# A change to a kernel

A Trainium2 kernel in raw Bass for eight cores. Each change is traced through the code before it is run; then its result is given, and at the end why.

## The inputs

From the reference program:

~~~python
kernel_name = 'mk_vit_tower_d2_tok_img768_r4_a6e4ff'
~~~

The reference program's inputs, by name, type and shape, before any split over the cores:

~~~text
x: float32 [32, 3, 96, 96]
L0_tok_W: float32 [192, 3, 16, 16]
L0_tok_b: float32 [192]
L0_attn_w_qkv: float32 [192, 576]
L0_attn_tab_vk: float32 [30, 16]
L0_attn_tab_hk: float32 [30, 16]
L0_attn_tab_vv: float32 [30, 16]
L0_attn_tab_hv: float32 [30, 16]
L0_attn_w_proj: float32 [192, 192]
L0_attn_b_proj: float32 [192]
L0_ffn_P: float32 [8, 192, 16]
L0_ffn_C: float32 [8, 64, 16]
L0_ffn_W1: float32 [8, 64, 16, 32]
L0_ffn_b1: float32 [8, 64, 32]
L0_ffn_W2: float32 [8, 64, 32, 16]
L0_ffn_b2: float32 [8, 64, 16]
L0_ffn_G1: float32 [128, 64]
L0_ffn_g1b: float32 [64]
L0_ffn_G2: float32 [64, 192]
L0_ffn_g2b: float32 [192]
L1_attn_norm_scale: float32 [192]
L1_attn_norm_bias: float32 [192]
L1_attn_W_attn: float32 [192, 576]
L1_attn_b_attn: float32 [576]
L1_attn_W_proj: float32 [192, 192]
L1_attn_b_proj: float32 [192]
L1_attn_sinks: float32 [12]
L1_attn_rezero: float32 [1]
L1_ffn_w_in: float32 [1024, 192]
L1_ffn_g_in: float32 [192]
L1_ffn_w_out: float32 [192, 512]
L1_ffn_g_out: float32 [512]
~~~

## The kernel

This version passes the check below. Parts that the changes do not touch are left out, as marked.

~~~python
import concourse.bass as bass
from concourse import mybir
from contextlib import ExitStack
F32, BF16 = mybir.dt.float32, mybir.dt.bfloat16
ACT, ALU, AX = mybir.ActivationFunctionType, mybir.AluOpType, mybir.AxisListType
CORES = 8
ALL_IMAGES, SIDE, PATCH = 32, 96, 16
IMAGES = ALL_IMAGES // CORES
GRID = SIDE // PATCH
TOK = GRID * GRID
NT = IMAGES * TOK
PER = 2
GROUPS = IMAGES // PER
GT = PER * TOK
E = 192
EC = E // 2
HEADS, HD = 12, 16
HP = 32
HG = HEADS // 4
QW = 64
NTW = (IMAGES - 1) * TOK + QW
PK = 3 * PATCH * PATCH // 128
ROWS, COLS = 7, 5
S_, R_, M_, H_, TOPK, G_ = 8, 16, 64, 32, 4, 64
CH = M_ * H_ // 128
UNITS = S_ * CH
HU = UNITS // 2
HELD = 48
W1_COLS = M_ * H_ + S_ * M_ * H_ // (S_ * R_)
FF = 512
LN_EPS, RMS_EPS, Q_EPS = 1e-5, 1e-6, 1e-5
NEG, TAKEN, SENTINEL = -1e30, -1e38, -3e38
ROUND = 1.5 * 2.0 ** 23
# ... lines 34 to 37 left out
MAIN, QUAD = 128, 32
LEFT = NT - MAIN
HALVES = 2
# ... lines 41 to 47 stand in the diff
    shape[axis] = n
    return ap.to_broadcast(shape)
def group(p):
    return slice(p * GT, (p + 1) * GT)
# ... lines 52 to 60 left out
KEY_SLOTS = ROWS + 1
class LayerNorm:
    def __init__(self, nc, tag, sem, sb, ps, banks, ident, eps, src, xnT, scale=None, bias=None):
        self.eps = eps
        self.nc, self.ps, self.banks, self.ident, self.src, self.xnT = nc, ps, banks, ident, src, xnT
        self.scale, self.bias = scale, bias
# ... lines 67 to 131 left out
class Attention:
    GROUP_COLS = 128
    TURNED = ((4, 5), (7, 6))
    SUMS = ((0, 1), (2, 3))
    def __init__(self, nc, tag, sem, sb, ps, ident, QT, KT, va, UT, start, rows, sinks=None):
        self.nc, self.ps, self.ident, self.QT, self.KT, self.va, self.UT = nc, ps, ident, QT, KT, va, UT
        self.start, self.sinks = start, sinks
        self.keys = TOK if sinks is None else TOK + 1
        self.probs = [sb(f"{tag}_probs{p}", [128, HEADS * QW]) for p in range(GROUPS)]
        self.pt = [sb(f"{tag}_probs_by_key{p}", [128, HEADS // 2, 128]) for p in range(GROUPS)]
        self.top, self.den = sb(f"{tag}_row_max", [128, GROUPS, HEADS]), sb(f"{tag}_row_sum", [128, GROUPS, HEADS])
# ... lines 143 to 148 stand in the diff
        self.turned_copied = [sem(f"{tag}_turned_copied{p}") for p in range(GROUPS)]
        self.sums_copied = [sem(f"{tag}_sums_copied{p}") for p in range(GROUPS)] if sinks is None else None
        self.n = 0
    def gpsimd(self, pool):
        for p in range(GROUPS):
            self.nc.gpsimd.memset(self.probs[p][:, :].rearrange("q (h x) -> q h x", x=QW)[:, :, self.keys:QW],
# ... lines 155 to 169 stand in the diff
            for bb in range(PER):
                at = g * NT + (p * PER + bb) * TOK
# ... lines 172 to 177 left out
    def turn(self, pe, p):
        pe.wait_ge(self.cleared, GROUPS)
        pe.wait_ge(self.exp_ready, p + 1)
        for n in range(HEADS // 2):
            pair = self.probs[p][:, n * 128:(n + 1) * 128]
            out = self.ps[:, self.TURNED[p][n // 4], n % 4 * 128:(n % 4 + 1) * 128]
            last = self.nc.tensor.transpose(out, pair, self.ident[:, :])
            if n == 3:
                last.then_inc(self.turned, 1)
        last.then_inc(self.turned, 1)
    def weighted_sums(self, pe, p):
        pe.wait_ge(self.shifted, GROUPS)
        pe.wait_ge(self.turned_copied[p], 2)
        for g in range(HG):
            for bb in range(PER):
                for j in range(4):
                    row, jj, quad = QW * (j % 2), j // 2, HP * out_quadrant(j)
                    at = g * GT + bb * TOK
                    out = self.ps[quad:quad + HP, self.SUMS[p][j % 2], at:at + TOK]
                    last = self.nc.tensor.matmul(out, self.va[row:row + TOK, p * PER + bb, 2 * g + jj, :],
                                                 self.pt[p][row:row + TOK, 2 * g + jj, QW * bb:QW * bb + TOK],
                                                 start=True, stop=True)
        last.then_inc(self.summed, 1)
    def spread_shares(self, pe, p, out):
        pe.wait_ge(self.share_ready, p + 1)
        queries = self.ident[:, :].rearrange("q (b x) -> q b x", x=QW)[:, :, 0:TOK]
        for g in range(HG):
            last = self.nc.tensor.matmul(images(out(g)), self.share[:, p, g, :, :].rearrange("q j d -> q (j d)"), queries,
                                         start=True, stop=True)
        last.then_inc(self.spread_done, 1)
    def by_head(self, ap):
        return ap.rearrange("q (j g) -> q j g", j=4)
    def scores_of(self, p):
        cols = p * self.GROUP_COLS
        return self.ps[:, 0:4, cols:cols + HG * self.keys].rearrange("q j (g k) -> q j g k", g=HG)
    def probs_of(self, p):
        return self.probs[p][:, :].rearrange("q (g j x) -> q j g x", j=4, g=HG)
    def shift(self, dve, p):
        nc, top = self.nc, self.top[:, p, :]
        dve.wait_ge(self.scored, GROUPS)
        nc.vector.reduce_max(self.by_head(top), self.scores_of(p), AX.X).then_inc(self.steps, 1)
        self.n += 1
        dve.wait_ge(self.steps, self.n)
        nc.vector.tensor_tensor(self.probs_of(p)[:, :, :, 0:self.keys], self.scores_of(p),
                                spread(self.by_head(top), 3, self.keys), ALU.subtract).then_inc(self.shifted, 1)
    def scalar_exp(self, act, p):
        act.wait_ge(self.shifted, p + 1)
        part = self.probs[p][:, :].rearrange("q (h x) -> q h x", x=QW)[:, :, 0:self.keys]
        self.nc.scalar.activation(part, part, ACT.Exp).then_inc(self.exp_ready, 1)
    def sum_up(self, dve, p):
        dve.wait_ge(self.exp_ready, p + 1)
        self.nc.vector.reduce_sum(self.by_head(self.den[:, p, :]), self.probs_of(p)[:, :, :, 0:self.keys], AX.X).then_inc(
            self.steps, 1)
        self.n += 1
        dve.wait_ge(self.steps, self.n)
        self.nc.vector.reciprocal(self.inverse[:, p, :].rearrange("q (g odd jj) -> q g jj odd", g=HG, odd=2),
                                  self.den[:, p, :].rearrange("q (jj odd g) -> q g jj odd", g=HG, odd=2)).then_inc(
            self.steps, 1)
        self.n += 1
        dve.wait_ge(self.steps, self.n)
        if self.sinks is not None:
            dve.wait_ge(self.cleared, GROUPS + 1)
        self.nc.vector.tensor_copy(self.share[:, p, :, :, 0:HD].rearrange("q g j d -> q (g j) d"),
                                   spread(self.inverse[:, p, :], 2, HD)).then_inc(self.share_ready, 1)
    def copy_turned(self, eng, copy, p, half):
        eng.wait_ge(self.turned, 2 * p + half + 1)
        first, last = 4 * half, (4, HEADS // 2)[half]
        copy(self.pt[p][:, first:last, :].rearrange("k n q -> k (n q)"),
             self.ps[:, self.TURNED[p][half], 0:(last - first) * 128]).then_inc(self.turned_copied[p], 1)
    def copy_sums(self, eng, copy, p, half):
        eng.wait_ge(self.summed, p + 1)
        rows = slice(64 * half, 64 * (half + 1))
        copy(self.UT[rows, :, group(p)], self.ps[rows, self.SUMS[p][half], 0:HG * GT].rearrange(
            "f (g q) -> f g q", g=HG)).then_inc(self.sums_copied[p], 1)
# ... lines 252 to 272 left out
X_LOADS = [(0, 1), (1, 2), (2, 4), (4, PK)]
EARLY_PACKS = ("w1", "qkv0", "places0", "keys0", "sums0")
def program(nc, ins, shapes, ins_types, out):
    with ExitStack() as ctx:
        def sem(name):
            return ctx.enter_context(nc.semaphore(name))
        def allocator(stack):
            return lambda name, shape, dt=F32: stack.enter_context(nc.sbuf_tensor(name, shape, dt))
        sb, opening, closing = allocator(ctx), ExitStack(), ExitStack()
        early, late = allocator(opening), allocator(closing)
        ps = ctx.enter_context(nc.psum_tensor("banks", [128, 8, 512], F32))
        held, tiles, loaded = {}, {}, {}
# ... lines 285 to 306 left out
        def await_pack(eng, pack):
            eng.wait_ge(loaded[pack], 16 * len(tiles[pack]))
# ... lines 309 to 311 left out
        ident = held["ident"]
        h0, h1, h2, h3 = (sb(f"h{k}", [GT, GROUPS, E]) for k in range(4))
        hb0, hb1, hb2 = (sb(f"h{k}_and_bias", [GT, GROUPS, E]) for k in range(3))
# ... lines 315 to 327 stand in the diff
        zT, z_rest = sb("zT", [128, MAIN + QUAD]), sb("z_rest", [128, NT])
# ... lines 329 to 336 left out
        marked_ready, e_exp, weighed = sem("scores_marked_ready"), sem("expert_exp_ready"), sem("experts_weighed")
        best_centred, best_exp_ready = sem("best_centred"), sem("best_exp_ready")
        share_steps, e_shared = sem("share_steps"), sem("expert_exp_shared")
        wt_turned, w_totalled = sem("weights_turned"), sem("w_totalled")
        wt_copied = [sem(f"weights_copied{h}") for h in range(HALVES)]
# ... lines 342 to 352 left out
        xnT0 = early("xnT0", [EC, 2, NTW])
# ... lines 354 to 360 stand in the diff
        q0_classed, q0_ready = sem("q0_classed"), sem("q0_ready")
        q0_by_column, q0_halved = sem("q0_by_column"), sem("q0_halved")
        o0_classed, o0_ready, out0_done = sem("o0_classed"), sem("o0_ready"), sem("out0_product")
        h1_ready, h2_ready, h3_ready = sem("h1_ready"), sem("h2_ready"), sem("h3_ready")
# ... lines 365 to 367 left out
        attn0 = Attention(nc, "a0", sem, early, ps, ident, QT0, KT0, va0, UT0, None, HD)
        opening.close()
        ctx.enter_context(closing)
        W = M_ + TOPK
        sc, marked = late("expert_scores", [128, HALVES, VH, W]), late("scores_marked", [128, HALVES, VH, W])
        best, wanted = late("best", [128, HALVES, VH, 8]), late("wanted", [128, HALVES, VH, 8])
        ex, best_exp = late("expert_exp", [128, HALVES, VH, M_]), late("best_exp", [128, HALVES, VH, TOPK])
        total = late("exp_total", [128, HALVES, VH])
        xnT2 = late("xnT2_and_ones", [EC + 1, 2, NTW])
# ... lines 377 to 386 stand in the diff
        q1_ready, k1_parts, k1_folded, k1_ready, v1_ready = (sem("q1_ready"), sem("k1_parts"), sem("k1_folded"),
                                                             sem("k1_ready"), sem("v1_ready"))
# ... lines 389 to 412 left out
        def head_columns(bank, rows=128):
            return ps[0:rows, bank, 0:HG * NT]
# ... lines 415 to 430 left out
        def weights_of(i):
# ... lines 432 to 439 stand in the diff
            n = len(heads) * NT
# ... lines 441 to 449 stand in the diff
        HALF = HH * M_
# ... lines 451 to 457 stand in the diff
            lo, hi = X_LOADS[k]
            eng.dma_start(emb[:, lo:hi, :], ins["emb"][:, lo:hi, :]).then_inc(emb_loaded[k], 16)
        with nc.Block() as block:
# ... lines 461 to 487 left out
            def _(pe):
# ... lines 489 to 514 left out
                for bank, w, done in ((4, "wq0", q0_done), (5, "wk0", k0_done)):
                    wide = held[w].shape[3]
                    for g in range(HG):
                        for a in range(2):
                            for first_row in range(0, 128, wide):
                                last = nc.tensor.matmul(ps[first_row:first_row + wide, bank, g * NT:(g + 1) * NT],
# ... lines 521 to 539 stand in the diff
                cols, to = position_classes(base[:, :]), [position_classes(head_columns(bank)) for bank in (6, 7)]
# ... lines 541 to 551 left out
                pe.wait_ge(q0_ready, 1)
# ... lines 553 to 582 stand in the diff
                await_pack(pe, "choice")
# ... lines 584 to 601 left out
                    last.then_inc(e_scored, 1)
# ... lines 603 to 616 stand in the diff
                    for qq in range(0, S_ // 2, 2):
# ... lines 618 to 631 left out
                def first(i):
                    if i == 1:
                        pe.wait_ge(z_copied, 2)
                    if i >= 3:
                        pe.wait_ge(mult_done, i - 2)
                    to, _ = by_bank(i)
                    for n, u in enumerate(sextet(i)):
                        half, c, j = unit(u)
                        s = HH * half + j
                        last = nc.tensor.matmul(to[:, n // 3, n % 3 * NT:(n % 3 + 1) * NT],
                                                w_stack[:, s, c * 128:(c + 1) * 128], z_stack[:, s, :], start=True,
                                                stop=True)
                    last.then_inc(h_done, 1)
                def second(k):
# ... lines 646 to 652 stand in the diff
                                             wt[0:M_, 2 * HH * half + j, :], start=half == 0, stop=False,
                                             skip_group_check=True)
                    pe.wait_ge(mult_done, (4 * k + 3) // 6 + 1)
                    for u in range(4 * k, 4 * k + 4):
                        j = unit(u)[2]
                        last = nc.tensor.matmul(to[HP * j:HP * j + R_, :], held["W2"][:, u * R_:(u + 1) * R_],
# ... lines 659 to 669 stand in the diff
                for i in range(SEXTETS):
# ... lines 671 to 674 left out
                    if i == TURN_AT + 1:
                        pe.wait_ge(wt_copied[1], 1)
# ... lines 677 to 685 stand in the diff
                pe.wait_ge(comb_ready, 1)
# ... lines 687 to 690 left out
                pe.wait_ge(gated_ready, 1)
# ... lines 692 to 731 stand in the diff
                for p in range(GROUPS):
                    pe.wait_ge(x_quantised, p + 1)
                    for a in range(2):
# ... lines 735 to 741 stand in the diff
                        for a in range(2):
# ... lines 743 to 750 left out
                for p in range(GROUPS):
                    pe.wait_ge(y_quantised, p + 1)
                    for a in range(4):
                        last = nc.tensor.transpose(bank_bf16(128, 2 + p, 4 * GT)[:, a * GT:(a + 1) * GT],
# ... lines 755 to 760 stand in the diff
                    last.then_inc(down_done, 1)
            @block.scalar
            def _(act):
# ... lines 764 to 773 left out
                nc.scalar.mul(base[:, :], head_columns(4), HD ** -0.5).then_inc(base_ready, 1)
# ... lines 775 to 796 stand in the diff
                    norm1.scalar(act, p)
# ... lines 798 to 813 left out
                for i in range(SEXTETS):
# ... lines 815 to 820 left out
                    if i == TURN_AT + 3:
                        act.wait_ge(wt_turned, 2)
                        copy_weights(nc.scalar.copy, 1, range(HH - 1), range(2))
# ... lines 824 to 838 stand in the diff
                preload(ACT.Sqrt, 2)
                await_pack(act, "attention1")
# ... lines 841 to 854 stand in the diff
                preload(ACT.Sqrt, 4)
                for p in range(GROUPS):
                    act.wait_ge(f_measured, 2 * p + 2)
# ... lines 858 to 863 stand in the diff
                def silu(p):
# ... lines 865 to 886 left out
            def _(dve):
# ... lines 888 to 901 left out
                for p in range(GROUPS):
                    dve.wait_ge(q0_halved, p + 1)
                    nc.vector.tensor_tensor(q_of_group(QT0[:, :], p), q_of_group(QT0[:, :], p),
                                            q_of_group(head_columns(6), p), ALU.add).then_inc(q0_ready, 1)
                attn0.shift(dve, 0)
# ... lines 907 to 920 stand in the diff
                    nc.vector.tensor_tensor(h1[:, p, :], ps[0:GT, 1 + p, 0:E], hb0[:, p, :], ALU.add).then_inc(h1_ready, 1)
# ... lines 922 to 950 left out
                def shares(h):
                    dve.wait_ge(best_exp_ready, h + 1)
                    nc.vector.reduce_sum(total[:, h, :], best_exp[:, h, :, :], AX.X).then_inc(share_steps, 1)
                    dve.wait_ge(share_steps, 2 * h + 1)
                    nc.vector.reciprocal(total[:, h, :], total[:, h, :]).then_inc(share_steps, 1)
# ... lines 956 to 963 stand in the diff
# ... lines 964 to 966 left out
# ... lines 967 to 994 stand in the diff
# ... lines 995 to 1035 left out
                def shared_out(p):
                    dve.wait_ge(attn1.summed, p + 1)
                    dve.wait_ge(share1_ready, p + 1)
                    for half in range(2):
                        rows = slice(64 * half, 64 * (half + 1))
# ... lines 1041 to 1052 stand in the diff
                    attended_again(p)
# ... lines 1054 to 1077 left out
                dve.wait_ge(f_rooted, GROUPS)
# ... lines 1079 to 1085 stand in the diff
                    dve.wait_ge(silu_ready, p + 1)
# ... lines 1087 to 1107 left out
                for p in range(GROUPS):
                    dve.wait_ge(down_done, p + 1)
                    nc.vector.scalar_tensor_tensor(res[:, p, :], ps[0:GT, p, 0:E], y_dq[:, p:p + 1], h3[:, p, :],
                                                   ALU.mult, ALU.add).then_inc(res_ready, 1)
            @block.gpsimd
# ... lines 1113 to 1119 stand in the diff
                    nc.gpsimd.tensor_tensor(dst[:, :, :], src[:, :, :], spread(bias, 1, GROUPS), ALU.add).then_inc(
# ... lines 1121 to 1163 left out
                attn1.gpsimd(pool)
# ... lines 1165 to 1178 stand in the diff
                nc.gpsimd.tensor_tensor(yg[:, 0, :], y[:, 0, :], held["gb_out"][0:GT, :], ALU.mult).then_inc(y0_gained, 1)
def laid_out(x, x_own, np, bf16):
# ... lines 1181 to 1185 left out
    tok_w = a["L0_tok_W"].reshape(E, PK, 128).transpose(1, 2, 0)
# ... lines 1187 to 1193 stand in the diff
        return w.reshape(2, EC, -1).transpose(1, 0, 2)
# ... lines 1195 to 1236 left out
    keys, halves = classes(a["L0_attn_tab_vk"], a["L0_attn_tab_hk"], False), z(2, 64, KEY_SLOTS, 4, HP)
# ... lines 1238 to 1264 left out
        for odd in range(2):
# ... lines 1266 to 1331 left out
    for core in range(CORES):
# ... lines 1333 to 1343 left out
~~~

## The check

Each version is built for the chip and then run in the instruction-level simulator with its race detector on. The run must end, and the outputs must be finite and agree with the reference within bounds. A version can fail by a data race, a semaphore race, a deadlock, NaN or inf, wrong values, a read of memory that it has not written, or a refusal by the build. The simulator fills memory that was never written with NaN and refuses most reads of bytes that still belong to an earlier tile.

## Change 1, to the kernel above

~~~diff
--- before.py
+++ after.py
@@ -41,7 +41,7 @@
 HH = S_ // HALVES
 VH = HH + 1
 W1_CHUNKS = 4
-W_CHUNKS, W_CHUNK, W_FROM, W_AT, TURN_AT = 4, 512, 6, 18, 4
+W_PIECES, W_WITH, W_AT, TURN_AT = ((0, 0, 1024), (0, 1024, 2048), (1, 0, 768)), (3, 4, 6), 9, 4
 def spread(ap, axis, n):
     ap = ap.unsqueeze(axis)
     shape = list(ap.shape)
@@ -143,6 +143,7 @@
         self.inverse = sb(f"{tag}_sums_inverse", [128, GROUPS, HEADS])
         self.share, self.share_ready = sb(f"{tag}_share", [128, GROUPS, HG, 4, rows]), sem(f"{tag}_share")
         self.spread_done = sem(f"{tag}_shares_spread")
+        self.masked, self.sunk = (sem(f"{tag}_masked"), sem(f"{tag}_sinks_set")) if sinks is not None else (None, None)
         self.cleared, self.scored, self.shifted = sem(f"{tag}_cleared"), sem(f"{tag}_scored"), sem(f"{tag}_shifted")
         self.steps, self.exp_ready = sem(f"{tag}_softmax_steps"), sem(f"{tag}_exp")
         self.turned, self.summed = sem(f"{tag}_turned"), sem(f"{tag}_summed")
@@ -155,15 +156,18 @@
                                   0.0).then_inc(self.cleared, 1)
         if self.sinks is not None:
             self.nc.gpsimd.memset(self.share[:, :, :, :, HD:], 0.0).then_inc(self.cleared, 1)
-    def start_scores(self, pe):
-        ident, mask, ones = self.start
+    def mask(self, pe):
+        ident, mask = self.start
         for j in range(4):
             to = self.ps[:, j, 0:GROUPS * self.GROUP_COLS].rearrange("q (p x) -> q p x", p=GROUPS)
-            self.nc.tensor.matmul(to[:, :, 0:HG * self.keys], ident, spread(mask, 1, GROUPS), start=True, stop=False,
-                                  skip_group_check=True)
-            self.nc.tensor.matmul(to[:, :, TOK:HG * self.keys:self.keys], ones,
-                                  spread(self.sinks[0:1, j * HG:(j + 1) * HG], 1, GROUPS), start=False, stop=False,
-                                  skip_group_check=True)
+            last = self.nc.tensor.matmul(to[:, :, 0:HG * self.keys], ident, spread(mask, 1, GROUPS), start=True,
+                                         stop=False, skip_group_check=True)
+        last.then_inc(self.masked, 1)
+    def set_sinks(self, act):
+        act.wait_ge(self.masked, 1)
+        sinks = self.sinks[:, :].rearrange("q (j g) -> q j g", j=4)
+        for p in range(GROUPS):
+            self.nc.scalar.copy(self.scores_of(p)[:, :, :, TOK], sinks).then_inc(self.sunk, 1)
     def scores(self, pe, p):
         cols = p * self.GROUP_COLS
         for g in range(HG):
@@ -315,13 +319,14 @@
         biases_added = sem("biases_added")
         scaled_bias, scaled_bias_ready = sb("bp1_times_rezero", [GT, E]), sem("bp1_times_rezero_ready")
         w_q = [sb("w_in_rounded", [EC, 2, 2 * FF], BF16), sb("w_out_rounded", [128, 4, E], BF16)]
-        w_sums, all_ones = sb("w_sums", [128, 2, W_CHUNKS]), sb("all_ones", [128, 128])
-        w_total, w_step, w_inv = sb("w_totals", [128, 2]), sb("w_steps", [128, 2]), sb("w_inverse", [128, 2])
+        w_sums, all_ones = sb("w_sums", [128, len(W_PIECES)]), sb("all_ones", [128, 128])
+        w_step, w_inv = sb("w_steps", [128, 2]), sb("w_inverse", [128, 2])
         w_unit = sb("w_units", [128, 2])
         sums_cleared, w_measured = sem("w_sums_cleared"), sem("w_measured")
-        w_scaled, w_rounded = sem("w_scaled"), sem("w_rounded")
+        w_scaled, w_clipped, w_rounded = sem("w_scaled"), sem("w_clipped"), sem("w_rounded")
         zeros, zeros_ready = sb("zeros", [128, 512], BF16), sem("zeros_ready")
         act_junk = sb("act_junk", [1, 9])
+        w_twice = sb("weights_twice", [128, HALVES, VH, 2, M_])
         w_stack = sb("w1_parts_by_row", [STACK, S_, M_ * H_], BF16)
         w1_cut, w1_stacked = sem("w1_cut"), sem("w1_parts_stacked")
         xnT1 = sb("xnT1", [EC, 2, NT])
@@ -354,7 +359,7 @@
         base, QT0, KT0 = early("q0_scaled", [128, HG * NT]), early("QT0", [128, HG * NT]), early("KT0", [128, HG * NT])
         va0, va0_started = early("va0", [128, IMAGES, HEADS // 2, HP]), sem("va0_started")
         UT0, OT0 = early("UT0", [128, HG, NT]), early("OT0", [HEADS // HG * HD, HG, NT])
-        share0, share0_ready = early("share0", [HEADS // HG * HD, HG, NT]), sem("share0_ready")
+        share0, share0_ready = early("share0", [HEADS // HG * HD, GROUPS, HG * GT]), sem("share0_ready")
         pads0, pads1 = sem("pads0_cleared"), sem("pads1_cleared")
         q0_done, k0_done, v0_done = sem("q0_product"), sem("k0_product"), sem("v0_product")
         base_ready, k0_ready, v0_ready = sem("q0_scaled"), sem("k0_ready"), sem("v0_ready")
@@ -377,10 +382,10 @@
         QT1, KT1 = late("QT1", [128, HG * NT]), late("KT1", [128, HG * NT])
         k1_roped = late("k1_roped_parts", [128, HG * NT])
         va1 = late("va1", [128, IMAGES, HEADS // 2, HP])
-        norm2 = LayerNorm(nc, "ln2", sem, late, ps, (3, 4), ident, held["eps"][0:GT, 0:1], h2, xnT2[:, :, 0:NT], held["norm_scale"],
+        norm2 = LayerNorm(nc, "ln2", sem, late, ps, (5, 6), ident, held["eps"][0:GT, 0:1], h2, xnT2[:, :, 0:NT], held["norm_scale"],
                           held["norm_bias"])
         attn1 = Attention(nc, "a1", sem, late, ps, ident, QT1, KT1, va1, None,
-                          (held["identb"][:, :], held["mask1"][:, :], all_ones[0:1, :]), HP, held["sinks"])
+                          (held["identb"][:, :], held["mask1"][:, :]), HP, held["sinks"])
         hiding = ExitStack()
         hidden = allocator(hiding)("hidden", [128, HELD * NT])
         q1_done, k1_done, v1_done = sem("q1_product"), sem("k1_product"), sem("v1_product")
@@ -432,8 +437,10 @@
             half, _, j = unit(6 * i)
             at = half * 2 * HH + (HH if unit(sextet(i)[-1])[0] != half else j)
             return wt[:, at:at + len(sextet(i)), :]
+        def place_of_turned(h, j):
+            return ((6, j * NT), (7, HALVES * NT), (6, 0))[0 if j < HH - 1 else 1 + h]
         def turned_weights(h, j):
-            bank, at = ((6, j * NT), (7, HALVES * NT), (6, 0))[0 if j < HH - 1 else 1 + h]
+            bank, at = place_of_turned(h, j)
             return ps[:, bank, at:at + NT]
         def copy_weights(copy, h, heads, reps):
             own = wt[:, 2 * HH * h:2 * HH * (h + 1), :].rearrange("p (r j) t -> p r (j t)", r=2)
@@ -441,9 +448,8 @@
             src = turned_weights(h, heads[0]) if n == NT else ps[:, 6, 0:n]
             copy(own[:, reps[0]:reps[-1] + 1, heads[0] * NT:heads[0] * NT + n],
                  spread(src, 1, len(reps))).then_inc(wt_copied[h], 1)
-        WEIGHT_CHUNKS = [(k, c) for k, n in enumerate((2 * 2 * FF, 4 * E)) for c in range(-(-n // W_CHUNK))]
-        def weight_totals():
-            return ps[:, 6, 512 - 2 * W_CHUNKS:512]
+        def weight_total(k):
+            return ps[:, 6, 510 + k:511 + k]
         def stay_warm(n, bank):
             for _ in range(n):
                 nc.tensor.matmul(ps[:, bank, :], zeros[:, 0:128], zeros[:, :], start=True, stop=True)
@@ -451,7 +457,7 @@
         SBANK = (6, 7)
         def preload(function, column):
             nc.scalar.activation(act_junk[0:1, column:column + 1], zeros[0:1, 0:1], function)
-        VBANK = 6
+        VBANK0, VBANK1 = 6, 7
         def bank_bf16(rows, bank, width):
             return ps[0:rows, bank, :].bitcast(BF16)[:, 0:width]
         def load_x(eng, k):
@@ -521,19 +527,21 @@
                                                         held[w][:, a, g, :], xnT0[:, a, 0:NT], start=a == 0, stop=a == 1,
                                                         skip_group_check=True)
                     last.then_inc(done, 1)
-                def values(xnT, step, w, done):
-                    for b in range(IMAGES):
+                def values(xnT, step, w, bank, done, of):
+                    for b in of:
                         for odd in range(2):
                             for a in range(2):
                                 last = nc.tensor.matmul(
-                                    ps[QW * odd:QW * (odd + 1), VBANK, b * EC:(b + 1) * EC], xnT[:, a, b * step:b * step + QW],
+                                    ps[QW * odd:QW * (odd + 1), bank, b * EC:(b + 1) * EC], xnT[:, a, b * step:b * step + QW],
                                     w[:, a, odd * EC:(odd + 1) * EC], start=a == 0, stop=a == 1)
                     last.then_inc(done, 1)
-                def by_classes(matrices, src, bank, done):
+                def by_classes(matrices, src, bank, done, meanwhile):
                     out = head_columns(bank, matrices.shape[2])
                     for n, (cols, to) in enumerate(zip(position_classes(src), position_classes(out))):
                         last = nc.tensor.matmul(to, matrices[:, n, :], cols, start=n == 0, stop=n == CLASSES - 1,
                                                 skip_group_check=True)
+                        if n == ROWS - 1:
+                            meanwhile()
                     last.then_inc(done, 1)
                 await_pack(pe, "keys0")
                 pe.wait_ge(base_ready, 1)
@@ -553,30 +561,28 @@
                 attn0.scores(pe, 0)
                 pe.wait_ge(q0_ready, 2)
                 attn0.scores(pe, 1)
-                values(xnT0, TOK, held["wv0"], v0_done)
-                stay_warm(3, 7)
-                pe.wait_ge(attn0.shifted, 1)
-                stay_warm(3, 7)
+                values(xnT0, TOK, held["wv0"], VBANK0, v0_done, range(IMAGES))
+                stay_warm(2, 7)
+                attn0.turn(pe, 0)
+                stay_warm(1, 7)
                 pe.wait_ge(v0_ready, 1)
-                attn0.turn(pe, 0)
                 attn0.turn(pe, 1)
-                pe.wait_ge(attn0.shifted, GROUPS)
-                stay_warm(2, 1)
-                for p in range(GROUPS):
-                    attn0.weighted_sums(pe, p)
-                    stay_warm(2, (4, 7)[p])
-                for p in range(GROUPS):
-                    attn0.spread_shares(pe, p, lambda g: ps[0:4 * HD, 4, g * NT + p * GT:g * NT + (p + 1) * GT])
+                attn0.weighted_sums(pe, 0)
+                stay_warm(1, 2)
+                attn0.weighted_sums(pe, 1)
+                shares_to = lambda p: lambda g: ps[0:4 * HD, 4 + p, g * GT:(g + 1) * GT]
+                attn0.spread_shares(pe, 0, shares_to(0))
                 await_pack(pe, "sums0")
                 for p in range(GROUPS):
                     attn0.await_sums(pe, p)
-                by_classes(held["value_classes"], UT0[:, :, :].rearrange("p g t -> p (g t)"), 0, o0_classed)
+                by_classes(held["value_classes"], UT0[:, :, :].rearrange("p g t -> p (g t)"), 0, o0_classed,
+                           lambda: attn0.spread_shares(pe, 1, shares_to(1)))
                 def project_out(p, w, src, done):
                     for g in range(HG):
                         last = nc.tensor.matmul(ps[0:GT, 1 + p, 0:E], src[:, g, group(p)], w[:, g, :], start=g == 0,
                                                 stop=g == HG - 1)
                     last.then_inc(done, 1)
-                stay_warm(2, 5)
+                stay_warm(2, 7)
                 for p in range(GROUPS):
                     pe.wait_ge(o0_ready, p + 1)
                     project_out(p, held["wp0"], OT0, out0_done)
@@ -603,14 +609,15 @@
                 def turn_weights(h, heads):
                     pe.wait_ge(weighed, h + 1)
                     for j in heads:
-                        for k in range(2):
-                            nc.tensor.matmul(turned_weights(h, j)[M_ * k:M_ * (k + 1), 0:MAIN], ex[:, h, j, :],
-                                             ident[:, :], start=True, stop=True)
-                    for k in range(2):
-                        rows = slice(M_ * k, M_ * (k + 1))
-                        for j in heads:
-                            last = nc.tensor.matmul(turned_weights(h, j)[rows, MAIN:NT], ex[:, h, HH, :],
-                                                    ident[:, QUAD * j:QUAD * j + LEFT], start=True, stop=True)
+                        nc.tensor.transpose(turned_weights(h, j)[:, 0:MAIN], w_twice[:, h, j, :, :].rearrange(
+                            "t k m -> t (k m)"), ident[:, :])
+                    of_rest = ident[:, :].rearrange("t (j x) -> t j x", x=QUAD)
+                    for run in (heads[:HH - 1], heads[HH - 1:]):
+                        if run:
+                            bank, at = place_of_turned(h, run[0])
+                            to = ps[:, bank, at:at + len(run) * NT].rearrange("m (j t) -> m j t", t=NT)
+                            last = nc.tensor.matmul(to[:, :, MAIN:NT], w_twice[:, h, HH, :, :].rearrange("t k m -> t (k m)"),
+                                                    of_rest[:, run[0]:run[-1] + 1, 0:LEFT], start=True, stop=True)
                     last.then_inc(wt_turned, 1)
                 for n in range(3):
                     pe.wait_ge(z_cut, (1, 3, 4)[n])
@@ -646,7 +653,7 @@
                     half, c, _ = unit(4 * k)
                     to = ps[:, 7, half * NT:(half + 1) * NT]
                     if c == 0:
-                        pe.wait_ge(wt_copied[half], 3 - half)
+                        pe.wait_ge(wt_copied[half], 2)
                         for j in range(HH):
                             s = HH * half + j
                             nc.tensor.matmul(to[HP * j:HP * (j + 1), :], held["b2"][:, s * HP:(s + 1) * HP],
@@ -659,11 +666,12 @@
                                                 hidden[:, at_unit(u):at_unit(u) + NT], start=False,
                                                 stop=u % HU >= HU - 4, skip_group_check=True)
                     last.then_inc(y_done, 1)
-                for i in range(3):
+                for i in range(2):
                     first(i)
-                pe.wait_ge(share_steps, 2)
-                stay_warm(5, 6)
+                stay_warm(3, 4)
                 turn_weights(0, range(HH))
+                stay_warm(4, 4)
+                first(2)
                 await_pack(pe, "experts")
                 await_pack(pe, "w2")
                 quartets = 0
@@ -677,9 +685,11 @@
                         turn_weights(1, range(HH - 1, HH))
                     if i == W_AT:
                         pe.wait_ge(wt_copied[1], 2)
-                        pe.wait_ge(w_measured, len(WEIGHT_CHUNKS))
-                        nc.tensor.matmul(weight_totals(), all_ones[:, :], w_sums[:, :, :].rearrange("p k c -> p (k c)"),
-                                         start=True, stop=True).then_inc(w_totalled, 1)
+                        pe.wait_ge(w_measured, len(W_PIECES))
+                        for n, (k, _, _) in enumerate(W_PIECES):
+                            last = nc.tensor.matmul(weight_total(k), all_ones[:, :], w_sums[:, n:n + 1], start=n == 0,
+                                                    stop=n > 0, skip_group_check=True)
+                        last.then_inc(w_totalled, 1)
                     while quartets < UNITS // 4 and 4 * quartets + 3 <= sextet(i)[-1]:
                         second(quartets)
                         quartets += 1
@@ -692,40 +702,49 @@
                 for p in range(GROUPS):
                     nc.tensor.matmul(ps[0:GT, 1 + p, 0:E], gated[:, group(p)], held["G2"][:, :], start=True,
                                      stop=True).then_inc(g2_done, 1)
-                stay_warm(11, 7)
+                stay_warm(4, 7)
+                pe.wait_ge(h2_ready, GROUPS)
+                await_pack(pe, "attention1")
+                attn1.mask(pe)
+                stay_warm(5, 7)
                 for p in range(GROUPS):
                     norm2.tensor(pe, p)
-                await_pack(pe, "attention1")
                 pe.wait_ge(pads1, 2)
                 norm2.await_tokens(pe)
-                for bank, w, done in ((5, "wk1", k1_done), (6, "wq1", q1_done)):
-                    for g in range(HG):
-                        for a in range(2):
-                            last = nc.tensor.matmul(ps[:, bank, g * NT:(g + 1) * NT], held[w][:, a, g, :],
-                                                    xnT2[:, a, 0:NT], start=a == 0, stop=a == 1)
-                    last.then_inc(done, 1)
+                def heads_of(w, bank, g):
+                    for a in range(2):
+                        last = nc.tensor.matmul(ps[:, bank, g * NT:(g + 1) * NT], held[w][:, a, g, :], xnT2[:, a, 0:NT],
+                                                start=a == 0, stop=a == 1)
+                    return last
+                for g in range(HG):
+                    last = heads_of("wk1", 5, g)
+                last.then_inc(k1_done, 1)
+                for g in range(HG - 1):
+                    heads_of("wq1", 6, g)
                 pe.wait_ge(k1_parts, 1)
                 nc.tensor.matmul(head_columns(4), held["fold"][:, :], k1_roped[:, :], start=True, stop=True).then_inc(
                     k1_folded, 1)
-                attn1.start_scores(pe)
-                stay_warm(1, 7)
+                heads_of("wq1", 6, HG - 1).then_inc(q1_done, 1)
+                values(xnT2, TOK, held["wv1"], VBANK1, v1_done, range(PER))
+                pe.wait_ge(attn1.sunk, GROUPS)
                 pe.wait_ge(q1_ready, 1)
                 pe.wait_ge(k1_ready, 1)
                 attn1.scores(pe, 0)
                 attn1.scores(pe, 1)
-                values(xnT2, TOK, held["wv1"], v1_done)
-                pe.wait_ge(attn1.shifted, 1)
-                stay_warm(3, 7)
+                values(xnT2, TOK, held["wv1"], VBANK1, v1_done, range(PER, IMAGES))
+                stay_warm(3, 5)
                 attn1.turn(pe, 0)
-                stay_warm(2, 7)
+                stay_warm(1, 6)
                 pe.wait_ge(v1_ready, 1)
+                attn1.turn(pe, 1)
+                shares_to = lambda p: lambda g: ps[:, 4 + p, g * GT:(g + 1) * GT]
+                pe.wait_ge(attn1.turned_copied[0], 2)
+                attn1.spread_shares(pe, 0, shares_to(0))
                 attn1.weighted_sums(pe, 0)
-                attn1.turn(pe, 1)
-                for p in range(GROUPS):
-                    attn1.spread_shares(pe, p, lambda g: ps[:, 4 + p, g * GT:(g + 1) * GT])
+                attn1.spread_shares(pe, 1, shares_to(1))
                 attn1.weighted_sums(pe, 1)
                 for p in range(GROUPS):
-                    stay_warm(2, 7)
+                    stay_warm((0, 2)[p], 7)
                     pe.wait_ge(o1_ready, 2 * p + 2)
                     project_out(p, held["wp1"], OT1, out1_done)
                 stay_warm(18, 7)
@@ -735,7 +754,7 @@
                         last = nc.tensor.transpose(bank_bf16(EC, 2 + p, 2 * GT)[:, a * GT:(a + 1) * GT],
                                                    xq[:, p, a * EC:(a + 1) * EC], held["identb"][0:GT, 0:GT])
                     last.then_inc(x_turned, 1)
-                pe.wait_ge(w_rounded, 6)
+                pe.wait_ge(w_rounded, 1)
                 for p in range(GROUPS):
                     pe.wait_ge(x_copied, p + 1)
                     for n in (1, 0):
@@ -755,6 +774,7 @@
                                                    yq[:, p, a * 128:(a + 1) * 128], held["identb"][0:GT, 0:GT])
                     last.then_inc(y_turned, 1)
                     pe.wait_ge(y_copied, p + 1)
+                    pe.wait_ge(w_rounded, 2)
                     for a in range(4):
                         last = nc.tensor.matmul(ps[0:GT, p, 0:E], yqT[p][:, a * GT:(a + 1) * GT], w_q[1][:, a, :],
                                                 start=a == 0, stop=a == 3)
@@ -775,22 +795,23 @@
                 act.wait_ge(q0_by_column, 1)
                 for p in range(GROUPS):
                     nc.scalar.copy(q_of_group(QT0[:, :], p), q_of_group(head_columns(7), p)).then_inc(q0_halved, 1)
-                def copy_values(va, done, ready):
-                    act.wait_ge(done, 1)
-                    nc.scalar.copy(va[:, :, :, 0:HD], ps[:, VBANK, 0:IMAGES * EC].rearrange(
+                def copy_values(va, bank, done, times, ready):
+                    act.wait_ge(done, times)
+                    nc.scalar.copy(va[:, :, :, 0:HD], ps[:, bank, 0:IMAGES * EC].rearrange(
                         "k (b h d) -> k b h d", b=IMAGES, d=HD)).then_inc(ready, 1)
+                attn0.scalar_exp(act, 0)
                 act.wait_ge(va0_started, 1)
-                copy_values(va0, v0_done, v0_ready)
-                attn0.scalar_exp(act, 0)
+                copy_values(va0, VBANK0, v0_done, 1, v0_ready)
                 attn0.scalar_exp(act, 1)
                 attn0.copy_turned(act, nc.scalar.copy, 0, 1)
+                attn0.copy_turned(act, nc.scalar.copy, 1, 0)
                 attn0.copy_turned(act, nc.scalar.copy, 1, 1)
-                attn0.copy_sums(act, nc.scalar.copy, 0, 0)
-                attn0.copy_sums(act, nc.scalar.copy, 0, 1)
-                attn0.copy_sums(act, nc.scalar.copy, 1, 0)
-                act.wait_ge(attn0.spread_done, GROUPS)
-                nc.scalar.copy(share0[:, :, :].rearrange("f g t -> f (g t)"), head_columns(4)[0:4 * HD, :]).then_inc(
-                    share0_ready, 1)
+                for p in range(GROUPS):
+                    for half in range(2):
+                        attn0.copy_sums(act, nc.scalar.copy, p, half)
+                for p in range(GROUPS):
+                    act.wait_ge(attn0.spread_done, p + 1)
+                    nc.scalar.copy(share0[:, p, :], ps[0:4 * HD, 4 + p, 0:HG * GT]).then_inc(share0_ready, 1)
                 preload(ACT.Sqrt, 7)
                 norm1.scalar_roots(act)
                 for p in range(GROUPS):
@@ -824,15 +845,14 @@
                     if i == TURN_AT + 4:
                         act.wait_ge(wt_turned, 3)
                         copy_weights(nc.scalar.copy, 1, range(HH - 1, HH), range(2))
-                    if i == W_FROM:
+                    if i == W_WITH[0]:
                         await_pack(act, "ffn")
                         act.wait_ge(sums_cleared, 2)
-                    if i >= W_FROM and (i - W_FROM) % 2 == 0 and (i - W_FROM) // 2 < len(WEIGHT_CHUNKS):
-                        k, c = WEIGHT_CHUNKS[(i - W_FROM) // 2]
-                        flat = held[("w_in", "w_out")[k]].rearrange("p a n -> p (a n)")
-                        cols = slice(c * W_CHUNK, min((c + 1) * W_CHUNK, flat.shape[1]))
-                        nc.scalar.activation(w_q[k][:, :, :].rearrange("p a n -> p (a n)")[:, cols], flat[:, cols], ACT.Abs,
-                                             accum_out=w_sums[0:flat.shape[0], k, c:c + 1]).then_inc(w_measured, 1)
+                    if i in W_WITH:
+                        n = W_WITH.index(i)
+                        k, lo, hi = W_PIECES[n]
+                        w, to = (ap[:].rearrange("p a n -> p (a n)")[:, lo:hi] for ap in (held[("w_in", "w_out")[k]], w_q[k]))
+                        nc.scalar.activation(to, w, ACT.Abs, accum_out=w_sums[0:w.shape[0], n:n + 1]).then_inc(w_measured, 1)
                 act.wait_ge(g1_done, 1)
                 nc.scalar.activation(gated[:, :], ps[0:G_, 0, 0:NT], ACT.Gelu_apprx_tanh,
                                      bias=held["g1b"]).then_inc(gated_ready, 1)
@@ -841,14 +861,22 @@
                 act.wait_ge(pads1, 2)
                 norm2.scalar_roots(act)
                 norm2.scalar(act, 0)
+                attn1.set_sinks(act)
+                def round_weights(k):
+                    act.wait_ge(w_clipped, 2 * k + 2)
+                    w = held[("w_in", "w_out")[k]]
+                    nc.scalar.activation(w_q[k][:], w, ACT.Identity, bias=held["eps"][0:w.shape[0], 3:4]).then_inc(
+                        w_rounded, 1)
+                round_weights(0)
                 act.wait_ge(k1_folded, 1)
                 nc.scalar.copy(KT1[:, :], head_columns(4)).then_inc(k1_ready, 1)
                 preload(ACT.Exp, 3)
                 attn1.scalar_exp(act, 0)
-                copy_values(va1, v1_done, v1_ready)
-                attn1.copy_turned(act, nc.scalar.copy, 0, 0)
+                copy_values(va1, VBANK1, v1_done, 2, v1_ready)
                 attn1.scalar_exp(act, 1)
-                attn1.copy_turned(act, nc.scalar.copy, 1, 0)
+                for p in range(GROUPS):
+                    for half in range(2):
+                        attn1.copy_turned(act, nc.scalar.copy, p, half)
                 for p in range(GROUPS):
                     act.wait_ge(attn1.spread_done, p + 1)
                     nc.scalar.copy(share1[:, p, :], ps[:, 4 + p, 0:HG * GT]).then_inc(share1_ready, 1)
@@ -858,6 +886,7 @@
                     nc.scalar.activation(f_root[:, p:p + 1], f_mv[:, p, 1:2], ACT.Sqrt, bias=held["eps"][0:GT, 2:3],
                                          scale=1.0 + RMS_EPS).then_inc(f_rooted, 1)
                 preload(ACT.Silu, 5)
+                round_weights(1)
                 def copy_x(p):
                     act.wait_ge(x_turned, p + 1)
                     nc.scalar.copy(xqT[p][:, :], bank_bf16(EC, 2 + p, 2 * GT)).then_inc(x_copied, 1)
@@ -907,14 +936,13 @@
                 attn0.shift(dve, 1)
                 attn0.copy_turned(dve, nc.vector.tensor_copy, 0, 0)
                 attn0.sum_up(dve, 0)
-                attn0.copy_turned(dve, nc.vector.tensor_copy, 1, 0)
                 attn0.sum_up(dve, 1)
-                attn0.copy_sums(dve, nc.vector.tensor_copy, 1, 1)
-                dve.wait_ge(share0_ready, 1)
                 dve.wait_ge(o0_classed, 1)
                 for p in range(GROUPS):
+                    dve.wait_ge(share0_ready, p + 1)
                     nc.vector.tensor_tensor(OT0[:, :, group(p)], head_columns(0)[0:64, :].rearrange(
-                        "f (g t) -> f g t", g=HG)[:, :, group(p)], share0[:, :, group(p)], ALU.mult).then_inc(o0_ready, 1)
+                        "f (g t) -> f g t", g=HG)[:, :, group(p)], share0[:, p, :].rearrange("f (g t) -> f g t", g=HG),
+                                            ALU.mult).then_inc(o0_ready, 1)
                 dve.wait_ge(biases_added, 1)
                 def attended(p):
                     dve.wait_ge(out0_done, p + 1)
@@ -956,8 +984,10 @@
                 def weigh(h):
                     dve.wait_ge(e_shared, h + 1)
                     dve.wait_ge(marked_ready, h + 1)
-                    nc.vector.scalar_tensor_tensor(ex[:, h, :, :], marked[:, h, :, 0:M_], TAKEN, ex[:, h, :, :],
-                                                   ALU.is_lt, ALU.mult).then_inc(weighed, 1)
+                    for k in range(2):
+                        last = nc.vector.scalar_tensor_tensor(w_twice[:, h, :, k, :], marked[:, h, :, 0:M_], TAKEN,
+                                                              ex[:, h, :, :], ALU.is_lt, ALU.mult)
+                    last.then_inc(weighed, 1)
                 find_best(0)
                 centre_best(0)
                 shares(0)
@@ -967,28 +997,23 @@
                 weigh(0)
                 shares(1)
                 dve.wait_ge(wt_turned, 1)
-                for r in range(2):
-                    copy_weights(nc.vector.tensor_copy, 0, range(HH - 1), range(r, r + 1))
+                copy_weights(nc.vector.tensor_copy, 0, range(HH - 1), range(2))
                 for i in range(SEXTETS):
                     if i == 1:
                         mark(1)
                     if i == 3:
                         weigh(1)
                     if i == 0:
-                        dve.wait_ge(wt_copied[0], 3)
+                        dve.wait_ge(wt_copied[0], 2)
                     if sextet(i)[-1] >= HU and 6 * i <= HU:
                         dve.wait_ge(wt_copied[1], 2)
                     if i == W_AT + 1:
                         dve.wait_ge(w_totalled, 1)
-                        nc.vector.reduce_sum(w_total[:, :], weight_totals().rearrange("p (k c) -> p k c", k=2),
-                                             AX.X).then_inc(w_scaled, 1)
+                        for k, size in enumerate((E * 2 * FF, E * FF)):
+                            nc.vector.tensor_scalar(w_step[:, k:k + 1], weight_total(k), 1.0 / size, Q_EPS,
+                                                    ALU.mult, ALU.max).then_inc(w_scaled, 1)
                     if i == W_AT + 2:
-                        dve.wait_ge(w_scaled, 1)
-                        for k, size in enumerate((E * 2 * FF, E * FF)):
-                            nc.vector.tensor_scalar(w_step[:, k:k + 1], w_total[:, k:k + 1], 1.0 / size, Q_EPS, ALU.mult,
-                                                    ALU.max).then_inc(w_scaled, 1)
-                    if i == W_AT + 3:
-                        dve.wait_ge(w_scaled, 3)
+                        dve.wait_ge(w_scaled, 2)
                         nc.vector.reciprocal(w_inv[:, :], w_step[:, :]).then_inc(w_scaled, 1)
                         nc.vector.tensor_scalar(w_unit[:, :], w_step[:, :], 1.0 / 127.0, None, ALU.mult).then_inc(w_scaled, 1)
                     if 6 * i >= HELD:
@@ -1041,12 +1066,10 @@
                         nc.vector.tensor_tensor(OT1[rows, :, group(p)], ps[rows, attn1.SUMS[p][half], 0:HG * GT].rearrange(
                             "f (g q) -> f g q", g=HG), share1[rows, p, :].rearrange("f (g q) -> f g q", g=HG),
                                                 ALU.mult).then_inc(o1_ready, 1)
-                attn1.shift(dve, 0)
-                attn1.shift(dve, 1)
-                attn1.copy_turned(dve, nc.vector.tensor_copy, 0, 1)
-                attn1.sum_up(dve, 0)
-                attn1.sum_up(dve, 1)
-                attn1.copy_turned(dve, nc.vector.tensor_copy, 1, 1)
+                for p in range(GROUPS):
+                    attn1.shift(dve, p)
+                for p in range(GROUPS):
+                    attn1.sum_up(dve, p)
                 for p in range(GROUPS):
                     shared_out(p)
                 for p in range(GROUPS):
@@ -1079,7 +1102,7 @@
                 inverted = n = greatest(f_root, f_amax, f_inverse, x_steps, 2)
                 for p in range(GROUPS):
                     n = quantise(p, xg, f_inverse, xq, x_steps, n, x_quantised)
-                dve.wait_ge(w_scaled, 5)
+                dve.wait_ge(w_scaled, 4)
                 value_of_step(f_root, f_amax, 0, f_dq, x_steps, inverted)
                 def gate(p):
                     dve.wait_ge(units_ready, 1)
@@ -1113,7 +1136,7 @@
             def _(pool):
                 nc.gpsimd.memset(xnT0[:, :, NT:NTW], 0.0).then_inc(pads0, 1)
                 attn0.gpsimd(pool)
-                nc.gpsimd.memset(w_sums[:, :, :], 0.0).then_inc(sums_cleared, 1)
+                nc.gpsimd.memset(w_sums[:, :], 0.0).then_inc(sums_cleared, 1)
                 nc.gpsimd.memset(all_ones[:, :], 1.0).then_inc(sums_cleared, 1)
                 def add_bias(dst, src, ready, bias):
                     pool.wait_ge(ready, GROUPS)
@@ -1165,14 +1188,12 @@
                 await_pack(pool, "attention1")
                 nc.gpsimd.tensor_scalar(scaled_bias[:, :], held["bp1"][:, :], held["rezero"][0:GT, :], None,
                                         ALU.mult).then_inc(scaled_bias_ready, 1)
-                pool.wait_ge(w_scaled, 4)
+                pool.wait_ge(w_scaled, 3)
                 for k, w in enumerate((held["w_in"], held["w_out"])):
                     nc.gpsimd.tensor_scalar(w, w, w_inv[0:w.shape[0], k:k + 1], ROUND, ALU.mult, ALU.add).then_inc(
-                        w_rounded, 1)
-                    pool.wait_ge(w_rounded, 3 * k + 1)
-                    nc.gpsimd.tensor_scalar(w, w, ROUND + 1.0, ROUND - 1.0, ALU.min, ALU.max).then_inc(w_rounded, 1)
-                    pool.wait_ge(w_rounded, 3 * k + 2)
-                    nc.gpsimd.tensor_scalar(w_q[k][:], w, ROUND, None, ALU.subtract).then_inc(w_rounded, 1)
+                        w_clipped, 1)
+                    pool.wait_ge(w_clipped, 2 * k + 1)
+                    nc.gpsimd.tensor_scalar(w, w, ROUND + 1.0, ROUND - 1.0, ALU.min, ALU.max).then_inc(w_clipped, 1)
                 pool.wait_ge(scaled_bias_ready, 1)
                 add_bias(hb2, h2, h2_ready, scaled_bias[:, :])
                 pool.wait_ge(y_ready, 1)
@@ -1187,7 +1208,7 @@
     out["emb"] = np.concatenate([xt, tok_w], axis=2).transpose(1, 0, 2)
     def by_token(v):
         return np.broadcast_to(v, (GT, v.shape[-1]))
-    out["eps"] = np.broadcast_to(np.array([LN_EPS, RMS_EPS, LN_EPS * RMS_EPS], f), (128, 3))
+    out["eps"] = np.broadcast_to(np.array([LN_EPS, RMS_EPS, LN_EPS * RMS_EPS, -ROUND], f), (128, 4))
     out["tok_b"], out["bp0"] = by_token(a["L0_tok_b"]), by_token(a["L0_attn_b_proj"])
     out["g2b"], out["bp1"] = by_token(a["L0_ffn_g2b"]), by_token(a["L1_attn_b_proj"])
     def rows(w):
~~~

### Trace

1. The diff, hunk by hunk.
 - Constants: three `W_PIECES` measured at ACT trips 3, 4 and 6; `W_AT` goes from 18 to 9.
 - Attention: `start_scores` becomes `mask` (PE, banks 0-3) plus `set_sinks` (ACT into PSUM), with semaphores `masked` and `sunk`.
 - Allocation: `w_sums` [128,3], no `w_total`, new `w_twice`, `w_clipped`; `share0` becomes [64, 2, 216].
 - `norm2` moves to banks 5 and 6; `weight_total(k)` is bank 6, column 510+k.
 - `values` takes a bank and images; `by_classes` gets `meanwhile`.
 - The PE order of both attentions changes; `turn_weights` uses transposes; `wt_copied[0]` now counts to 2.
 - ACT takes most copies and the last rounding of the weights; Pool stops at the clip; `eps` gains column 3.

2. Weight sums. `w_in` has 2·1024 = 2048 columns, cut at 1024; `w_out` has 4·192 = 768. Trip 3 writes `w_sums[0:96, 0:1]`, trip 4 column 1, trip 6 all 128 rows of column 2. Rows 96-127 of the first two come from the Pool memset, behind `sums_cleared` 2. Every element that PE reads has a writer.

3. Does piece 2, with `start=n == 0` false, add onto stale data in column 511? Piece 0 starts and clears the bits of all of bank 6 over four quadrants; piece 1 adds in column 510; piece 2 finds a clear bit in column 511 and overwrites. The Trainium skill's PSUM page states this idiom for disjoint columns. Turned weights end at column 3·144 = 432, and `wt_copied[1]` 2 precedes the write, so no copy is reading bank 6.

4. Counts of `w_scaled`: two steps give 1 and 2, the reciprocal 3, the unit 4. DVE waits 2 before the reciprocal, Pool waits 3 before `w_inv`, DVE waits 4 before the scales. All agree. PE at trip 9 needs `w_measured` 3, which ACT gives at trip 6. The printed `TURN_AT + 3` copy on ACT already feeds a PE wait two trips earlier, so PE's `first` runs ahead, and trip 9 asks for nothing later on ACT.

5. Rounding. Pool increments `w_clipped` to 1, waits 1, then 2; for k = 1 to 3, waits 3, then 4. ACT waits 2 and 4, adds `eps[:, 3:4]` = -ROUND, exact in fp32, and writes bf16 -1, 0 or 1. The earlier Abs output in `w_q` is ordered through `w_measured`, `w_totalled`, `w_scaled` and `w_clipped`. PE waits `w_rounded` 1 before `w_q[0]` and 2 before `w_q[1]`. Could ACT wait for a Pool that waits for ACT? The printed Pool lines before the clip wait only on the pack and `w_scaled`; `h2_ready` comes after.

6. `w_twice`. Two DVE instructions fill `[:, h, :, 0, :]` and `[:, h, :, 1, :]`, each [128, 5, 64]; only the second increments `weighed`. VectorE is a strict FIFO and the next op starts after the pipe drains, so the increment covers both. The transpose input is [128 tokens, 128], the output 128 columns. For the rest, `of_rest[:, run, 0:16]` picks rows 32j to 32j+15, as the four old matmuls did.
 Runs: `range(4)` gives 0-2 in bank 6 and 3 in bank 7 at 288; `range(3)` gives one run; `range(3,4)` gives one run at bank 6 column 0. Each call increments `wt_turned` once: 1, 2, 3. The padding rows hold the same products as the old `ex`. Growth is 5120 bytes per partition, and the total cannot be formed.

7. The removed `share_steps` wait: `weighed` 1 is raised by `weigh(0)`, which follows `shares(0)` on DVE, so it is stronger. `stay_warm(3, 4)` and `(4, 4)` precede `first(2)`; `by_bank` is left out, but three sextets are in flight before `mult_done` is asked for. `h_done` still comes in sextet order. DVE's copy now makes one increment; the old 3 was two DVE copies plus one other, so 2 is reached. The PE and DVE waits printed all say 2.

8. Attention 0. Values go to bank 6; `v0_ready` precedes `turn(1)`, which writes banks 7 and 6. `turn(0)` needs only `exp_ready` 1, which ACT now gives before the values copy. `turned_copied[0]` is DVE plus ACT, `turned_copied[1]` two from ACT. `stay_warm(1, 2)` follows the wait `shifted` GROUPS, so bank 2's scores are read.
 Shares go to banks 4 and 5, whose turned probabilities are already copied. `meanwhile` fires once at n = 6 and writes bank 5, leaving bank 0's accumulation bits alone. ACT copies 216 columns per group; DVE waits `share0_ready` p+1. The filler moves to bank 7, so it does not meet ACT's read of bank 5.

9. Attention 1 mask. PE waits `h2_ready` 2, so DVE has read banks 1 and 2; bank 0 was read before `gated_ready`. ACT writes sinks into banks 0-3 after `masked`; until `sunk` 2, PE uses banks 4-7 only. Are scores then added correctly? The mask's start set the bits, and an ACT write changes no bit. The sink column holds the plain value provided `scores`, whose body is left out, writes only TOK columns per head.

10. `self.sinks[:, :]` must have 128 rows to match `scores_of(p)[:, :, :, TOK]`, [128, 4, 3]. The old code read only row `[0:1, ...]`. The layout line is left out; that slice fits a tensor with several rows, but does not prove it. This stays open.

11. Bank reuse. `norm2` leaves banks 5 and 6 before `await_tokens`; k goes to 5, q to 6, fold to 4, values to 7. `stay_warm(3, 5)` follows `k1_parts`; `stay_warm(1, 6)` follows `q1_ready`; `turn(0)` into bank 4 follows `k1_ready`; `turn(1)` into 7 follows `v1_ready`. `v1_done` reaches 2 before ACT copies. `turned_copied[0]` 2 precedes `spread_shares` into 4 and 5. `stay_warm(2, 7)` follows `turned_copied[1]` 2.
 ACT order is exp 0, values, exp 1, four copies, shares; PE order is turn 0, v1, turn 1, shares. No cycle.

12. Forecast. No printed line gives a fault. The riskiest new access is ACT's sink write into PSUM between mask and scores, closed by `pe.wait_ge(attn1.sunk, GROUPS)`; the row count of `sinks` is the main doubt, and would show as a build refusal. A pass is the likelier result.

Verdict before the run: it passes the check (chance of passing: 79 in 100).

### Result

The version passed the check. It also gave the right result on a Trainium2 chip.

## Why change 1 passed

A near version failed with a data race:

~~~text
PsumBankConflict: PSUM bank conflict (core 0): Activation READ(banks) and the earlier PE WRITE(banks) both use PSUM bank 5, partitions 0-31, and nothing orders them: the earlier instruction is PE instruction #228 and engine Activation is only synchronized with PE instructions through #220.
Prior Instruction I-345 :  PE Matmult out=[dt.float32@banks_set+2560:[[4096, 128], [1, 512]]] in=[dt.bfloat16@zeros_set:[[512, 128], [1, 512]], dt.bfloat16@zeros_set:[[512, 128], [1, 128]]] start_tensor_calc=True stop_tensor_calc=True tile_size=(128, 128) tile_position=(0, 0) 
[cut]
~~~

From that version to this one:

~~~diff
--- before.py
+++ after.py
@@ -583,5 +583,5 @@
                                                 stop=g == HG - 1)
                     last.then_inc(done, 1)
-                stay_warm(2, 5)
+                stay_warm(2, 7)
                 for p in range(GROUPS):
                     pe.wait_ge(o0_ready, p + 1)
~~~

The place most easily broken is bank 5 in attention 0. `shares_to(1)` now sends group 1's shares to bank `4 + p` = 5, and ACT reads them with `nc.scalar.copy(share0[:, p, :], ps[0:4 * HD, 4 + p, 0:HG * GT])` after `spread_done` 2. PE issues its remaining class matmuls into bank 0 and then its filler matmuls, without a wait between; its next wait, `pe.wait_ge(o0_ready, p + 1)`, comes after them. Only the filler's bank keeps the two engines apart. `stay_warm(2, 7)` uses bank 7, whose turned probabilities were already copied: `weighted_sums(pe, 1)` waits for `turned_copied[1]` 2.

The near version kept `stay_warm(2, 5)`. The message names a PE matmul of `zeros` at `banks_set+2560`, which is 5 × 512, and an Activation read of bank 5; the printed message is cut before it names the read. Of ACT's printed reads of bank 5 in attention 0, the copy of the turned probabilities is already awaited through `turned_copied[0]` 2, which leaves the group 1 share copy. In the kernel before the change, both groups' shares went to bank 4, so the filler in bank 5 met no share copy, and bank 5's earlier turned probabilities were covered by `turned_copied[0]` 2.

The deciding rule is in the Trainium skill's PSUM page and in the message: two engines on one bank and quadrant need an order. The page calls this a hardware error, so the near version could fail on a chip too (not run).

The trace in hindsight. Step 8 decided it: the filler "does not meet ACT's read of bank 5"; it did not say why bank 7 is free. False: step 8's "needs only `exp_ready` 1", since `turn` also waits for `cleared` at `GROUPS`. False: step 5's "wait only on the pack and `w_scaled`", since Pool also waits for its own `w_clipped` at 1 and 3. False: step 6's "the next op starts after the pipe drains"; the VectorE page says an op that is not held starts earlier, and that the drain is no visibility fence. Miscounted: step 6's "four old matmuls", since the old loops issued two per head, eight for `range(HH)`. Too broad: step 7's "all say 2", since PE also waits for `wt_copied[1]` at 1 in trip `TURN_AT + 1`. Incomplete: step 4's "nothing later on ACT", since trip 9 also waits for `wt_copied[1]` 2, which ACT gives only in trip `TURN_AT + 4` = 8; that is still before trip 9. Step 4 leaned on left-out lines of the trip loops, and steps 7, 9 and 11 on left-out bodies (`by_bank`, `scores`, `norm2`, the reader of bank 5). The pass settles step 10's doubt about the rows of `sinks` and step 9's about `scores`.

To carry over. When a matmul's output moves to another PSUM bank, check every filler matmul issued after it on that bank and quadrant: it needs an order with the other engine's read, such as a wait, or a bank or quadrant whose readers were already awaited.
